# A change to a kernel

A Trainium2 kernel in raw Bass. Each change is traced through the code before it is run; then its result is given, and at the end why.

## The inputs

From the reference program:

~~~python
kernel_name = 'mk_macaron_d1_jaxref_r8_33ab12'
_drawn_inputs = setup_inputs
def setup_inputs(seed: int=0):
    np.random.seed(seed)
    _w = jnp.asarray
    def _L0_attn_setup():
        import jax, jax.numpy as jnp
        import numpy as np
        B, N, D = (4, 512, 128)
        EPS = 1e-05
        key = jax.random.key(seed)
        kx, kq, kk, kv, ka, kg, ko = jax.random.split(key, 7)
        s = D ** (-0.5)
        return {'x': jax.random.normal(kx, (B, N, D), dtype=jnp.float32), 'gamma': jnp.ones((D,), dtype=jnp.float32), 'wq': jax.random.normal(kq, (D, D), dtype=jnp.float32) * s, 'wk': jax.random.normal(kk, (D, D), dtype=jnp.float32) * s, 'wv': jax.random.normal(kv, (D, D), dtype=jnp.float32) * s, 'wa': jax.random.normal(ka, (D, 2 * D), dtype=jnp.float32) * s, 'wg': jax.random.normal(kg, (D, D), dtype=jnp.float32) * s, 'wo': jax.random.normal(ko, (D, D), dtype=jnp.float32) * s}
    _L0_attn_in = _L0_attn_setup()
    def _L0_ffn_setup():
        import jax, jax.numpy as jnp
        import numpy as np
        BLOCK = 16
        _GRID = jnp.array([0.0, 0.5, 1.0, 1.5, 2.0, 3.0, 4.0, 6.0], dtype=jnp.float32)
        _MID = jnp.array([0.25, 0.75, 1.25, 1.75, 2.5, 3.5, 5.0], dtype=jnp.float32)
        def fp4_quant_dequant(x):
            shape = x.shape
            xb = x.reshape(shape[:-1] + (shape[-1] // BLOCK, BLOCK))
            scale = jnp.max(jnp.abs(xb), axis=-1, keepdims=True) / 6.0
            scale = jnp.maximum(scale, jnp.float32(1e-12))
            xn = xb / scale
            idx = jnp.searchsorted(_MID, jnp.abs(xn))
            q = _GRID[idx] * jnp.sign(xn) * scale
            return q.reshape(shape)
        def fp4_linear(x, w):
            xq = fp4_quant_dequant(x)
            wq = fp4_quant_dequant(w)
            return jnp.einsum('bsk,nk->bsn', xq, wq)
        key = jax.random.key(seed)
        k1, k2, k3, k4 = jax.random.split(key, 4)
        H, I = (128, 352)
        x = jax.random.normal(k1, (4, 512, H), dtype=jnp.float32)
        w_gate = jax.random.normal(k2, (I, H), dtype=jnp.float32) * 0.02
        w_up = jax.random.normal(k3, (I, H), dtype=jnp.float32) * 0.02
        w_down = jax.random.normal(k4, (H, I), dtype=jnp.float32) * 0.02
        return {'x': x, 'w_gate': w_gate, 'w_up': w_up, 'w_down': w_down}
    _L0_ffn_in = _L0_ffn_setup()
    _d = {'L0_attn_x': _L0_attn_in['x'], 'L0_attn_gamma': _L0_attn_in['gamma'], 'L0_attn_wq': _L0_attn_in['wq'], 'L0_attn_wk': _L0_attn_in['wk'], 'L0_attn_wv': _L0_attn_in['wv'], 'L0_attn_wa': _L0_attn_in['wa'], 'L0_attn_wg': _L0_attn_in['wg'], 'L0_attn_wo': _L0_attn_in['wo'], 'L0_ffn_w_gate': _L0_ffn_in['w_gate'], 'L0_ffn_w_up': _L0_ffn_in['w_up'], 'L0_ffn_w_down': _L0_ffn_in['w_down']}
    _x0 = _d['L0_attn_x']
    _d['L0_attn_x'] = jax.random.normal(jax.random.fold_in(jax.random.key(seed), 1), (8, 256, 128), dtype=_x0.dtype)
    del _x0
    return _d
def setup_inputs(seed=0):
    import zlib
    import numpy as np
    out = dict(_drawn_inputs(seed))
    spreads = {'L0_attn_gamma': (1.0, 0.2)}
    factors = {'L0_ffn_w_gate': 4.936, 'L0_ffn_w_up': 4.626, 'L0_ffn_w_down': 4.722}
    for name, (base, spread) in spreads.items():
        noise = np.random.default_rng([zlib.crc32(name.encode()), seed]).standard_normal(out[name].shape)
        drawn = base * np.exp(spread * noise) if base else spread * noise
        out[name] = jnp.asarray(drawn.astype(out[name].dtype))
    for name, factor in factors.items():
        out[name] = (out[name] * factor).astype(out[name].dtype)
    return out
~~~

## The kernel

This version passes the check below. Parts that the changes do not touch are left out, as marked.

~~~python
from contextlib import ExitStack
import concourse.bass as bass
import numpy as np
from concourse import mybir
ALU = mybir.AluOpType
ACT = mybir.ActivationFunctionType
AX = mybir.AxisListType
F32 = mybir.dt.float32
BF16 = mybir.dt.bfloat16
I32 = mybir.dt.int32
P = 128
BANK = 512
BLOCK = 16
EPS = 1e-5
SIXTH = float(np.float32(1.0 / 6.0))
SCALE_MIN = 1e-12
TIE_DOWN = 1.0 + 2.0 ** -22
SQUARE_SCALE = float(2.0 ** 11 / np.sqrt(6.0))
FOURTH_SCALE = 2 * SQUARE_SCALE
MAGIC = float(2 ** 15 * round(4.0 / 3.0 * 2 ** 22 / 2 ** 15))
TO_INTEGER = float(1.5 * 2 ** 23)
TINY = 1e-18
def wait(eng, sem, value):
    if isinstance(value, int) and value <= 0:
        return
    eng.wait_ge(sem, value)
def macaron(nc, x, gamma, wq, wk, wv, wa, wg, wo, w_gate, w_up, w_down, out):
    B, N, D = x.shape
    I = w_gate.shape[0]
    assert D == P and N == 2 * P
    TILES = B * N // P
    PAIRS = TILES // 2
    PD = 2 * D
    PI = 2 * I
    QC = PD + PI
    QB = QC // BLOCK
    CH = [(c, min(P, I - c)) for c in range(0, I, P)]
    NCH = len(CH)
    GU_COLS = 2 * NCH * D
    W_COLS = GU_COLS + I
    REST = CH[-1][1]
    LOADS = 4
    TL = TILES // LOADS
    CHUNK = BANK
    CHUNKS = B * N // CHUNK
    CHUNK_TILES = CHUNK // P
    AHEAD = 4
    BATCHES = (((0, 1), (1, 1), (2, 2)), ((0, 2), (2, 2)))
    FIRST_ROUND = (0, len(BATCHES[0]) + PAIRS)
    ROUNDS = FIRST_ROUND[1] + len(BATCHES[1]) + PAIRS
    x_v = x.rearrange("b (s p) d -> p (b s) d", p=P)
    out_v = out.rearrange("b (s p) d -> p (b s) d", p=P)
    with ExitStack() as ctx:
        def sb(name, shape, dt=F32):
            return ctx.enter_context(nc.sbuf_tensor(name, shape, dt))
        def sem(name):
            return ctx.enter_context(nc.semaphore(name))
        psum = ctx.enter_context(nc.psum_tensor("psum", [P, 8, BANK], F32))
        x_tok = sb("x_tok", [P, TILES, D])
        ident = sb("ident", [P, P])
# ... lines 61 to 73 left out
        down_T = sb("down_T", [P, NCH, D])
# ... lines 75 to 86 left out
        q_in = sb("q_in", [P, 2, QC])
        q_amax = sb("q_amax", [P, 2, QB])
        q_nscale = sb("q_nscale", [P, 3, QB])
        q_inv = sb("q_inv", [P, 2, QB])
        q_val = sb("q_val", [P, 2, QC])
        q_round = sb("q_round", [P, 2, QC])
        q_fp4 = sb("q_fp4", [P, 2, QC])
        pre_T = sb("pre_T", [P, AHEAD, PD])
        xh_T = sb("xh_T", [P, 2, 2, NCH + 1, P])
        silu = sb("silu", [P, 2, 2, I])
        L = B * N
# ... lines 98 to 115 left out
        GATE, UP, TT, SQ, DN = 0, 1, 3, 5, 7
# ... lines 117 to 119 left out
        A_RI, A_QK, A_VG = (0, 6), (1, 3), (2, 4)
        A_XT = 5
        LOW, HIGH = (3, 4, 0, 1), (5, 6, 2, 7)
        OUT = HIGH
# ... lines 124 to 128 left out
        out_done = sem("out_done")
# ... lines 130 to 146 left out
        stated = sem("stated")
        varied = sem("varied")
        h_pad = sem("h_pad")
        pair_stated = sem("pair_stated")
        pair_varied = sem("pair_varied")
        norm_squared = sem("norm_squared")
        mean_turned = sem("mean_turned")
        norm_ready = sem("norm_ready")
        x_normed = sem("x_normed")
        q_amaxed = sem("q_amaxed")
        q_scaled = sem("q_scaled")
        q_inverse = sem("q_inverse")
        q_valued = sem("q_valued")
        q_squared = sem("q_squared")
        q_added = sem("q_added")
        q_rounded = sem("q_rounded")
        q_fp4ed = sem("q_fp4ed")
        q_turned = sem("q_turned")
        q_T_ready = sem("q_T_ready")
        gate_done = sem("gate_done")
        up_done = sem("up_done")
        silu_ready = sem("silu_ready")
        hid_ready = sem("hid_ready")
        down_ready = sem("down_ready")
        ffn_added = sem("ffn_added")
        a_normed = sem("a_normed")
        a_turned = sem("a_turned")
        a_T_ready = sem("a_T_ready")
        projected = sem("projected")
        a_squared = sem("a_squared")
        real_ready = sem("real_ready")
        qk_copied = sem("qk_copied")
        gate_ready = sem("gate_ready")
        kv_ready = sem("kv_ready")
        side_ready = sem("side_ready")
        radius2_ready = sem("radius2_ready")
        q_gate_ready = sem("q_gate_ready")
        y_half_ready = sem("y_half_ready")
        radius_ready = sem("radius_ready")
        denom_ready = sem("denom_ready")
        log_ready = sem("log_ready")
        recip_ready = sem("recip_ready")
        product_ready = sem("product_ready")
        t0_ready = sem("t0_ready")
        tangent_ready = sem("tangent_ready")
        atan_ready = sem("atan_ready")
        tanh_ready = sem("tanh_ready")
        turn_ready = sem("turn_ready")
        coef_ready = sem("coef_ready")
# ... lines 196 to 201 left out
        sin_ready = sem("sin_ready")
        kv_sined = sem("kv_sined")
        kv_cosined = sem("kv_cosined")
        scanned = sem("scanned")
        sin_back = sem("sin_back")
        cos_back = sem("cos_back")
        y_sum = sem("y_sum")
        y_ready = sem("y_ready")
        attn_out = sem("attn_out")
        attn_added = sem("attn_added")
        def pair_of(f, j):
            return f * PAIRS + j
        def batch(f, b):
            return FIRST_ROUND[f] + b
        def round_of(f, s):
            return FIRST_ROUND[f] + len(BATCHES[f]) + s
        def round_of_x(f, j):
            if j >= AHEAD:
                return round_of(f, j - AHEAD)
            return batch(f, [first <= j < first + n for first, n in BATCHES[f]].index(True))
        def cols_of(s):
            return (0 if s + AHEAD < PAIRS else PD), QC
        def q_slot(f, s):
            return (len(BATCHES[f]) + s) % 2
        def norm_count(f, j):
            return 2 * (j // 2 + 1) + f * 2 * (CHUNKS + PAIRS)
        def blocks(ap):
            return ap.rearrange("p (b k) -> p b k", k=BLOCK)
        def spread(ap, n):
            return ap.unsqueeze(2).to_broadcast([P, n, BLOCK])
        block = ctx.enter_context(nc.Block())
        @block.sync
        def _(sp):
            for n in range(LOADS):
                sp.dma_start(x_tok[:, n * TL:(n + 1) * TL, :], x_v[:, n * TL:(n + 1) * TL, :]).then_inc(x_in[n], 16)
                if n == 0:
                    sp.dma_start(w_raw[:, NCH * D:(2 * NCH - 1) * D].rearrange("p (c k) -> p c k", k=D),
                                 w_up[0:(NCH - 1) * P, :].rearrange("(c p) k -> p c k", p=P)).then_inc(w_in, 16)
                    sp.dma_start(w_raw[0:REST, (2 * NCH - 1) * D:2 * NCH * D], w_up[(NCH - 1) * P:I, :]).then_inc(w_in, 16)
            sp.dma_start(gamma_col[:, :], gamma.rearrange("(p o) -> p o", o=1)).then_inc(gamma_in, 16)
            for n, w in enumerate((wq, wk, wv, wg)):
                sp.dma_start(proj_raw[:, 2 + n, :], w).then_inc(proj_in, 16)
            sp.dma_start(proj_raw[:, 0:2, :], wa.rearrange("k (c n) -> k c n", c=2)).then_inc(proj_in, 16)
            sp.dma_start(wo_sb[:, :], wo).then_inc(proj_in, 16)
            for i in range(PAIRS):
                sp.wait_ge(ffn_added, pair_of(1, i) + 1)
                sp.dma_start(out_v[:, 2 * i:2 * i + 2, :], x_tok[:, 2 * i:2 * i + 2, :]).then_inc(out_done, 16)
            sp.wait_ge(out_done, 16 * PAIRS)
        @block.tensor
        def _(pe):
            def turn_batch(f, b):
                q, (first, n) = batch(f, b), BATCHES[f][b]
                pe.wait_ge(q_fp4ed, q + 1)
                wait(pe, q_T_ready, q)
                if f > 0:
                    pe.wait_ge(y_ready, b + 1)
                for k in range(2 * n):
                    mm = nc.tensor.transpose(psum[:, TT + b % 2, k * P:(k + 1) * P], q_fp4[:, b % 2, k * D:(k + 1) * D],
                                             ident[:, :])
                mm.then_inc(q_turned, 1)
            def turn(f, s):
                q, slot = round_of(f, s), q_slot(f, s)
                carried = s + AHEAD - PAIRS
                pe.wait_ge(q_fp4ed, q + 1)
                pe.wait_ge(q_T_ready, q)
                if f == 0 and carried >= 0:
                    pe.wait_ge(a_normed, 2 * carried + 2)
                    wait(pe, a_T_ready, carried)
                for t in range(2):
                    if f == 0 or carried < 0:
                        nc.tensor.transpose(psum[:, TT + t, NCH * P:(NCH + 1) * P], q_fp4[:, slot, t * D:(t + 1) * D], ident[:, :])
                    for c, (at, n) in enumerate(CH):
                        mm = nc.tensor.transpose(psum[0:n, TT + t, c * P:(c + 1) * P],
                                                 q_fp4[:, slot, PD + t * I + at:PD + t * I + at + n], ident[:, :])
                mm.then_inc(q_turned, 1)
            def x_T(j, t):
                if j < AHEAD:
                    return pre_T[:, j, t * P:(t + 1) * P]
                return xh_T[:, j % 2, t, NCH, :]
            def gate_mm(f, j, t):
                if t == 0:
                    pe.wait_ge(q_T_ready, round_of_x(f, j) + 1)
                    if f > 0 and j == 0:
                        pe.wait_ge(y_ready, 3)
                wait(pe, silu_ready, 2 * pair_of(f, j) + t)
                nc.tensor.matmul(psum[:, GATE, 0:I], x_T(j, t), gate_T[:, :], start=True, stop=True).then_inc(gate_done, 1)
            def up_mm(f, j):
                wait(pe, hid_ready, pair_of(f, j))
                if f > 0 and j == 0:
                    pe.wait_ge(y_ready, 4)
                    pe.wait_ge(attn_added, 3)
                for t in range(2):
                    mm = nc.tensor.matmul(psum[:, UP + t, 0:I], x_T(j, t), up_T[:, :], start=True, stop=True)
                mm.then_inc(up_done, 1)
            def down_mm(f, s):
                pe.wait_ge(q_T_ready, round_of(f, s) + 1)
                wait(pe, ffn_added, pair_of(f, s))
                if f > 0 and s == 0:
                    pe.wait_ge(attn_added, 4)
                for t in range(2):
                    for c, (at, n) in enumerate(CH):
                        mm = nc.tensor.matmul(psum[:, DN, t * D:(t + 1) * D], xh_T[0:n, s % 2, t, c, :], down_T[0:n, c, :],
                                              start=(c == 0), stop=(c == NCH - 1))
                mm.then_inc(down_ready, 1)
            def turn_down_weights():
                pe.wait_ge(w_fp4ed, 2)
                for c, (at, n) in enumerate(CH):
                    mm = nc.tensor.transpose(psum[0:n, DN, c * P:(c + 1) * P],
                                             w_raw[:, GU_COLS + at:GU_COLS + at + n], ident[:, :])
                mm.then_inc(w_turned, 1)
            def turn_a(i):
                pe.wait_ge(a_normed, 2 * i + 2)
                wait(pe, a_T_ready, i)
                for t in range(2):
                    at = (2 * i + t) * D
                    mm = nc.tensor.transpose(psum[:, A_XT, t * P:(t + 1) * P], a_norm[:, at:at + D], ident[:, :])
                mm.then_inc(a_turned, 1)
            def project(i):
                slot = i % 2
                pe.wait_ge(a_T_ready, i + 1)
                if i == 0:
                    pe.wait_ge(proj_ready, 1)
                    pe.wait_ge(hid_ready, PAIRS)
                    pe.wait_ge(silu_ready, 2 * PAIRS)
                if i == 1:
# ... lines 327 to 337 left out
            def project_out(c):
                pe.wait_ge(y_ready, c + 1)
                pe.wait_ge(scanned, 2 * c + 2)
                for t in range(CHUNK_TILES):
                    at = c * CHUNK + t * P
                    mm = nc.tensor.matmul(psum[:, OUT[c], t * D:(t + 1) * D], y_out[:, at:at + P], wo_sb[:, :],
                                          start=True, stop=True)
                mm.then_inc(attn_out, 1)
            def ffn_step(f, s):
                if s + 3 < PAIRS:
                    up_mm(f, s + 3)
                turn(f, s)
                if s + 3 < PAIRS:
                    gate_mm(f, s + 3, 1)
                down_mm(f, s)
                if s + 4 < PAIRS:
                    gate_mm(f, s + 4, 0)
            def turn_weights(m):
                for c, (at, n) in enumerate(CH):
                    mm = nc.tensor.transpose(psum[:, (GATE, UP)[m], at:at + n],
                                             w_raw[0:n, (m * NCH + c) * D:(m * NCH + c + 1) * D], ident[0:n, 0:n])
                mm.then_inc(w_turned, 1)
            pe.wait_ge(ident_ready, 1)
            pe.wait_ge(w_valued, 1)
# ... lines 362 to 390 left out
            down_mm(0, PAIRS - 1)
            for i in range(1, PAIRS):
                project(i)
                if i + 3 < PAIRS:
                    turn_a(i + 3)
            pe.wait_ge(kv_ready, PAIRS)
            pe.wait_ge(gate_ready, PAIRS)
            pe.wait_ge(qk_copied, PAIRS)
            project_out(0)
            project_out(1)
            turn_batch(1, 0)
            project_out(2)
            gate_mm(1, 0, 0)
            project_out(3)
            gate_mm(1, 0, 1)
            up_mm(1, 0)
            gate_mm(1, 1, 0)
            gate_mm(1, 1, 1)
            up_mm(1, 1)
            turn_batch(1, 1)
            gate_mm(1, 2, 0)
            up_mm(1, 2)
            gate_mm(1, 2, 1)
            gate_mm(1, 3, 0)
            for s in range(PAIRS):
                ffn_step(1, s)
        @block.scalar
        def _(act):
            def square_weights(n, a, b):
                act.wait_ge(w_valued, n)
                nc.scalar.activation(w_sq[:, a:b], w_raw[:, a:b], ACT.Square, scale=SQUARE_SCALE).then_inc(w_squared, 1)
            def turned_weights(m):
                act.wait_ge(w_turned, m + 1)
                nc.scalar.copy((gate_T, up_T)[m][:, :], psum[:, (GATE, UP)[m], 0:I]).then_inc(w_ready, 1)
            def down_weights():
                act.wait_ge(w_turned, 3)
                nc.scalar.copy(down_T[:, 0:NCH - 1, :], psum[:, DN, 0:(NCH - 1) * P].rearrange("p (c n) -> p c n", n=D)
                               ).then_inc(w_ready, 1)
                nc.scalar.copy(down_T[0:REST, NCH - 1, :], psum[0:REST, DN, (NCH - 1) * P:NCH * P]).then_inc(w_ready, 1)
            def norm_x(f, j, slot, at):
                act.wait_ge(norm_ready, norm_count(f, j))
                for t in range(2):
                    tile = 2 * j + t
                    nc.scalar.activation(q_in[:, slot, at + t * D:at + (t + 1) * D], x_tok[:, tile, :], ACT.Identity,
                                         scale=norm_scale[:, tile:tile + 1], bias=norm_shift[:, tile:tile + 1]
                                         ).then_inc(x_normed, 1)
            def square_batch(f, b):
                q, n = batch(f, b), BATCHES[f][b][1] * PD
                act.wait_ge(q_valued, q + 1)
                wait(act, q_rounded, q - 1)
                if f > 0:
                    act.wait_ge(attn_added, b + 1)
                nc.scalar.activation(sq_ps[:, b % 2 * CHUNK:b % 2 * CHUNK + n], q_val[:, b % 2, 0:n], ACT.Square,
                                     scale=FOURTH_SCALE).then_inc(q_squared, 1)
            def square(f, s):
                q, (lo, hi) = round_of(f, s), cols_of(s)
                act.wait_ge(q_valued, q + 1)
                act.wait_ge(q_rounded, q)
                nc.scalar.activation(sq_ps[:, lo:hi], q_val[:, q_slot(f, s), lo:hi], ACT.Square,
                                     scale=FOURTH_SCALE).then_inc(q_squared, 1)
            def copy_batch(f, b):
                first, n = BATCHES[f][b]
                act.wait_ge(q_turned, batch(f, b) + 1)
                nc.scalar.copy(pre_T[:, first:first + n, :].rearrange("p j n -> p (j n)"), psum[:, TT + b % 2, 0:n * PD]
                               ).then_inc(q_T_ready, 1)
            def copy(f, s):
                act.wait_ge(q_turned, round_of(f, s) + 1)
                n = NCH + 1 if s + AHEAD < PAIRS else NCH
                nc.scalar.copy(xh_T[:, s % 2, :, 0:n, :].rearrange("p t c k -> p t (c k)"), psum[:, TT:TT + 2, 0:n * P]
                               ).then_inc(q_T_ready, 1)
            def silu_gate(f, j, t):
                act.wait_ge(gate_done, 2 * pair_of(f, j) + t + 1)
                wait(act, hid_ready, pair_of(f, j) - 1)
                nc.scalar.activation(silu[:, j % 2, t, :], psum[:, GATE, 0:I], ACT.Silu).then_inc(silu_ready, 1)
            def norm_a(i):
                act.wait_ge(norm_ready, 2 * (CHUNKS + i + 1))
                slot = q_slot(0, PAIRS - AHEAD + i)
                for t in range(2):
                    tile = 2 * i + t
                    out = q_fp4[:, slot, t * D:(t + 1) * D] if i < AHEAD else a_norm[:, tile * D:(tile + 1) * D]
                    nc.scalar.activation(out, x_tok[:, tile, :], ACT.Identity, scale=norm_scale[:, tile:tile + 1],
                                         bias=norm_shift[:, tile:tile + 1]).then_inc(a_normed, 1)
            def copy_a(i):
                if i < AHEAD:
                    act.wait_ge(q_turned, round_of(0, PAIRS - AHEAD + i) + 1)
                    turned = psum[:, TT:TT + 2, NCH * P:(NCH + 1) * P]
                else:
                    act.wait_ge(a_turned, i - AHEAD + 1)
                    wait(act, projected, i - AHEAD + 1)
                    turned = psum[:, A_XT, 0:PD].rearrange("p (t k) -> p t k", t=2)
                nc.scalar.copy(a_T[:, i % AHEAD, :].rearrange("p (t k) -> p t k", t=2), turned).then_inc(a_T_ready, 1)
            def take(i):
                slot = i % 2
                act.wait_ge(projected, i + 1)
                wait(act, kv_ready, i - 1)
                wait(act, q_gate_ready, i - 1)
                wait(act, radius2_ready, i - 1)
                nc.scalar.copy(qk[:, slot, :, :].rearrange("p h n -> p (h n)"), psum[:, A_QK[slot], :]).then_inc(qk_copied, 1)
                nc.scalar.activation(a_sq[:, slot, :, :].rearrange("p h n -> p (h n)"), psum[:, A_RI[slot], :],
                                     ACT.Square).then_inc(a_squared, 1)
                nc.scalar.activation(gate[:, slot, :], psum[:, A_VG[slot], N:2 * N], ACT.Silu).then_inc(gate_ready, 1)
            def norm_later(f, s):
                if s + AHEAD < PAIRS:
                    norm_x(f, s + AHEAD, q_slot(f, s), 0)
            def ffn_step(f, s):
                copy(f, s)
                if f == 0 and s + AHEAD >= PAIRS:
                    copy_a(s + AHEAD - PAIRS)
                if s + 3 < PAIRS:
                    silu_gate(f, s + 3, 1)
                if s + 4 < PAIRS:
                    silu_gate(f, s + 4, 0)
                if f == 0 and 0 <= s + AHEAD + 1 - PAIRS < AHEAD:
                    norm_a(s + AHEAD + 1 - PAIRS)
                if s + 2 < PAIRS:
                    square(f, s + 2)
# ... lines 507 to 567 left out
            for c in range(CHUNKS):
                act.wait_ge(log_ready, c + 1)
                nc.scalar.activation(psum[:, LOW[c], :], psum[:, LOW[c], :], ACT.Exp, scale=-1.0).then_inc(recip_ready, 1)
            for c in range(CHUNKS):
                at = slice(c * CHUNK, (c + 1) * CHUNK)
                low, high = psum[:, LOW[c], :], psum[:, HIGH[c], :]
                act.wait_ge(tangent_ready, c + 1)
                nc.scalar.activation(low, tangent[:, at], ACT.Arctan, scale=-2.0).then_inc(atan_ready, 1)
                act.wait_ge(denom_ready, c + 1)
                nc.scalar.activation(high, high, ACT.Tanh, scale=0.5).then_inc(tanh_ready, 1)
                act.wait_ge(atan_ready, c + 1)
                nc.scalar.activation(low, low, ACT.Copy, scale=float(1.0 / np.pi)).then_inc(turn_ready, 1)
            nc.scalar.activation(warm[:, :], half_pi[:, :], ACT.Silu)
            for c in range(CHUNKS):
                at = slice(c * CHUNK, (c + 1) * CHUNK)
                act.wait_ge(frac_ready, c + 1)
                nc.scalar.activation(cosine[:, at], turns[:, at], ACT.Abs).then_inc(abs_ready, 1)
                nc.scalar.activation(sine[:, at], turns[:, at], ACT.Sin, scale=float(2 * np.pi)).then_inc(sin_ready, 1)
                act.wait_ge(abs_ready, c + 1)
                nc.scalar.activation(psum[:, LOW[c], :], cosine[:, at], ACT.Sin, scale=float(-2 * np.pi),
                                     bias=half_pi[:, 0:1]).then_inc(cos_ready, 1)
            norm_x(1, 0, 0, 0)
            norm_x(1, 1, 0, PD)
            square_batch(1, 0)
            copy_batch(1, 0)
            norm_x(1, 2, 1, 0)
            norm_x(1, 3, 1, PD)
            silu_gate(1, 0, 0)
            silu_gate(1, 0, 1)
            square_batch(1, 1)
            silu_gate(1, 1, 0)
            silu_gate(1, 1, 1)
            norm_later(1, 0)
            copy_batch(1, 1)
            norm_later(1, 1)
            silu_gate(1, 2, 0)
            square(1, 0)
            silu_gate(1, 2, 1)
            norm_later(1, 2)
            silu_gate(1, 3, 0)
            square(1, 1)
            norm_later(1, 3)
            for s in range(PAIRS):
                ffn_step(1, s)
        @block.gpsimd
        def _(pool):
            def layer_norm_scale(f, c):
                n = CHUNK_TILES
                at = slice(c * n, (c + 1) * n)
                turned = f * CHUNKS + c + 1
                count = turned + f * PAIRS
                pool.wait_ge(varied, turned * n)
                nc.gpsimd.tensor_scalar(norm_sq[:, at], mean_var[:, at, 1], EPS, None, ALU.add).then_inc(norm_squared, 1)
                nc.gpsimd.tensor_scalar(norm_shift[:, at], mean_var[:, at, 0], -1.0, None, ALU.mult).then_inc(mean_turned, 1)
                pool.wait_ge(norm_squared, count)
                nc.gpsimd.tensor_tensor(norm_scale[:, at], norm_sq[:, at], minus_half[:, 0:n], ALU.pow).then_inc(norm_ready, 1)
                pool.wait_ge(mean_turned, count)
                pool.wait_ge(norm_ready, 2 * count - 1)
                nc.gpsimd.tensor_tensor(norm_shift[:, at], norm_shift[:, at], norm_scale[:, at], ALU.mult
                                        ).then_inc(norm_ready, 1)
            def value(q, slot, lo, hi):
                n = (hi - lo) // BLOCK
                pool.wait_ge(q_inverse, q + 1)
                nc.gpsimd.tensor_tensor(blocks(q_val[:, slot, lo:hi]), blocks(q_in[:, slot, lo:hi]),
                                        spread(q_inv[:, slot, lo // BLOCK:hi // BLOCK], n), ALU.mult).then_inc(q_valued, 1)
            def fp4(q, slot, lo, hi):
                n = (hi - lo) // BLOCK
                pool.wait_ge(q_rounded, q + 1)
                pool.wait_ge(q_scaled, 2 * q + 2)
                wait(pool, q_turned, q - 1)
                nc.gpsimd.tensor_tensor(blocks(q_fp4[:, slot, lo:hi]), blocks(q_round[:, slot, lo:hi]),
                                        spread(q_nscale[:, q % 3, lo // BLOCK:hi // BLOCK], n), ALU.mult).then_inc(q_fp4ed, 1)
            def attn_norm_scale(i):
                at = slice(2 * i, 2 * i + 2)
                pool.wait_ge(pair_varied, 2 * i + 2)
                nc.gpsimd.tensor_scalar(pair_sq[:, i, :], pair_mean_var[:, i, :, 1], D + EPS, EPS * EPS,
                                        ALU.mult, ALU.add).then_inc(norm_squared, 1)
                nc.gpsimd.tensor_scalar(norm_shift[:, at], pair_mean_var[:, i, :, 0], -1.0, None, ALU.mult
                                        ).then_inc(mean_turned, 1)
                pool.wait_ge(norm_squared, CHUNKS + i + 1)
                nc.gpsimd.tensor_tensor(norm_scale[:, at], pair_sq[:, i, :], minus_half[:, 0:2], ALU.pow
                                        ).then_inc(norm_ready, 1)
                pool.wait_ge(mean_turned, CHUNKS + i + 1)
                pool.wait_ge(norm_ready, 2 * (CHUNKS + i) + 1)
                nc.gpsimd.tensor_tensor(norm_shift[:, at], norm_shift[:, at], norm_scale[:, at], ALU.mult
                                        ).then_inc(norm_ready, 1)
            def value_batch(f, b):
                value(batch(f, b), b % 2, 0, BATCHES[f][b][1] * PD)
            def fp4_batch(f, b):
                fp4(batch(f, b), b % 2, 0, BATCHES[f][b][1] * PD)
            def ffn_step(f, d):
                if d < PAIRS:
                    value(round_of(f, d), q_slot(f, d), *cols_of(d))
                if 1 <= d <= PAIRS:
                    fp4(round_of(f, d - 1), q_slot(f, d - 1), *cols_of(d - 1))
                if f == 0 and 4 <= d:
                    attn_norm_scale(d - 4)
            nc.gpsimd.memset(warm[:, :], 0.0).then_inc(warm_zero, 1)
            nc.gpsimd.memset(ident[:, :], 0.0).then_inc(ident_zero, 1)
            nc.gpsimd.memset(minus_half[:, :], -0.5).then_inc(consts, 1)
            nc.gpsimd.memset(half_pi[:, :], float(np.pi / 2)).then_inc(consts, 1)
            nc.gpsimd.memset(tiny[:, :], TINY).then_inc(consts, 1)
            nc.gpsimd.memset(zeros[:, :], 0.0).then_inc(consts, 1)
            pool.wait_ge(ident_zero, 1)
            nc.gpsimd.affine_select(out=ident[:, :], in_=ident[:, :], compare_op=ALU.not_equal, fill=1.0,
                                    base=0, pattern=[[-1, P]], channel_multiplier=1).then_inc(ident_ready, 1)
            pool.wait_ge(consts, 1)
            layer_norm_scale(0, 0)
            value_batch(0, 0)
# ... lines 677 to 679 left out
            fp4_batch(0, 1)
            pool.wait_ge(gamma_in, 16)
            nc.gpsimd.tensor_scalar(gamma_s[:, :], gamma_col[:, :], float(np.float32(np.sqrt(D))), None, ALU.mult
                                    ).then_inc(gamma_ready, 1)
# ... lines 684 to 690 left out
            def products(i):
                at, slot = slice(i * N, (i + 1) * N), i % 2
                pool.wait_ge(a_squared, i + 1)
                nc.gpsimd.tensor_tensor(radius[:, at], a_sq[:, slot, 0, :], a_sq[:, slot, 1, :], ALU.add
                                        ).then_inc(radius2_ready, 1)
                pool.wait_ge(qk_copied, i + 1)
                pool.wait_ge(gate_ready, i + 1)
                nc.gpsimd.tensor_tensor(q_gate[:, at], qk[:, slot, 0, :], gate[:, slot, :], ALU.mult
                                        ).then_inc(q_gate_ready, 1)
# ... lines 700 to 704 left out
            def sine_kv(c):
                at = slice(c * CHUNK, (c + 1) * CHUNK)
                pool.wait_ge(sin_ready, c + 1)
                pool.wait_ge(tangent_ready, c + 1)
                nc.gpsimd.tensor_tensor(y_half[:, at], kv[:, at], sine[:, at], ALU.mult).then_inc(kv_sined, 1)
            def sine_back(c):
                at = slice(c * CHUNK, (c + 1) * CHUNK)
                pool.wait_ge(scanned, 2 * c + 1)
                nc.gpsimd.tensor_tensor(y_half[:, at], sine[:, at], tangent[:, at], ALU.mult).then_inc(sin_back, 1)
            sine_kv(0)
            sine_kv(1)
            sine_back(0)
            sine_kv(2)
            sine_back(1)
            sine_kv(3)
            layer_norm_scale(1, 0)
            sine_back(2)
            sine_back(3)
            value_batch(1, 0)
            layer_norm_scale(1, 1)
            fp4_batch(1, 0)
            value_batch(1, 1)
            layer_norm_scale(1, 2)
            fp4_batch(1, 1)
            ffn_step(1, 0)
            layer_norm_scale(1, 3)
            for d in range(1, PAIRS + 1):
                ffn_step(1, d)
        @block.vector
        def _(dve):
            nc.vector.memset(psum[REST:P, TT:TT + 2, (NCH - 1) * P:NCH * P], 0.0).then_inc(h_pad, 1)
            nc.vector.memset(w_raw[REST:P, (NCH - 1) * D:NCH * D], 0.0).then_inc(w_pad, 1)
            nc.vector.memset(w_raw[REST:P, (2 * NCH - 1) * D:2 * NCH * D], 0.0).then_inc(w_pad, 1)
            def chunk_stats(f, c):
                done = f * CHUNKS + c
                wait(dve, varied, done * CHUNK_TILES)
                for t in range(CHUNK_TILES):
                    nc.vector.bn_stats(stats[:, t, :], x_tok[:, c * CHUNK_TILES + t, :]).then_inc(stated, 1)
                for t in range(CHUNK_TILES):
                    dve.wait_ge(stated, done * CHUNK_TILES + t + 1)
                    nc.vector.bn_aggr(mean_var[:, c * CHUNK_TILES + t, :], stats[:, t, :]).then_inc(varied, 1)
            def block_amax(amax, src):
                return nc.vector.tensor_reduce(amax, blocks(src), AX.X, ALU.max, apply_absolute_value=True)
            def round_add(out, sq, val, magic):
                return nc.vector.scalar_tensor_tensor(out=out, in0=sq, scalar=magic, in1=val, op0=ALU.add, op1=ALU.add)
            def round_subtract(out, sq, magic):
                return nc.vector.scalar_tensor_tensor(out=out, in0=sq, scalar=magic, in1=out, op0=ALU.add, op1=ALU.subtract)
            def scales(q, slot, lo, hi):
                a, b = lo // BLOCK, hi // BLOCK
                if lo < PD:
                    dve.wait_ge(x_normed, scales.x_tiles[q])
                block_amax(q_amax[:, slot, a:b], q_in[:, slot, lo:hi]).then_inc(q_amaxed, 1)
                dve.wait_ge(q_amaxed, q + 1)
                nc.vector.tensor_scalar(q_inv[:, slot, a:b], q_amax[:, slot, a:b], 4 * SIXTH * TIE_DOWN,
                                        4 * SCALE_MIN * TIE_DOWN, ALU.mult, ALU.max).then_inc(q_scaled, 1)
                wait(dve, q_fp4ed, q - 2)
                nc.vector.tensor_scalar(q_nscale[:, q % 3, a:b], q_amax[:, slot, a:b], -4 * SIXTH, -4 * SCALE_MIN,
                                        ALU.mult, ALU.min).then_inc(q_scaled, 1)
                dve.wait_ge(q_scaled, 2 * q + 1)
                nc.vector.reciprocal(q_inv[:, slot, a:b], q_inv[:, slot, a:b]).then_inc(q_inverse, 1)
            scales.x_tiles = {}
            for f in range(2):
# ... lines 767 to 770 left out
            def rounding(q, slot, lo, hi, sq):
                dve.wait_ge(q_squared, q + 1)
                wait(dve, q_fp4ed, q - 1)
                round_add(q_round[:, slot, lo:hi], sq, q_val[:, slot, lo:hi], MAGIC / 4).then_inc(q_added, 1)
                dve.wait_ge(q_added, q + 1)
                round_subtract(q_round[:, slot, lo:hi], sq, MAGIC / 4).then_inc(q_rounded, 1)
            def batch_scales(f, b):
                scales(batch(f, b), b % 2, 0, BATCHES[f][b][1] * PD)
            def batch_rounding(f, b):
                n = BATCHES[f][b][1] * PD
                rounding(batch(f, b), b % 2, 0, n, sq_ps[:, b % 2 * CHUNK:b % 2 * CHUNK + n])
            def hidden(f, j):
                dve.wait_ge(silu_ready, 2 * pair_of(f, j) + 2)
                dve.wait_ge(up_done, pair_of(f, j) + 1)
                nc.vector.tensor_tensor(q_in[:, q_slot(f, j), PD:QC].rearrange("p (t n) -> p t n", t=2), silu[:, j % 2, :, :], up_ps,
                                        ALU.mult).then_inc(hid_ready, 1)
            def leave(f, j):
                at = x_tok[:, 2 * j:2 * j + 2, :]
                dve.wait_ge(down_ready, pair_of(f, j) + 1)
                nc.vector.scalar_tensor_tensor(out=at, in0=down_ps, scalar=0.5, in1=at, op0=ALU.mult, op1=ALU.add
                                               ).then_inc(ffn_added, 1)
            def attn_stats(i):
                dve.wait_ge(ffn_added, i + 1)
                for t in range(2):
                    nc.vector.bn_stats(stats[:, t, :], x_tok[:, 2 * i + t, :]).then_inc(pair_stated, 1)
                for t in range(2):
                    dve.wait_ge(pair_stated, 2 * i + t + 1)
                    nc.vector.bn_aggr(pair_mean_var[:, i, t, :], stats[:, t, :]).then_inc(pair_varied, 1)
            def after_hidden(f, d):
                if d < PAIRS:
                    dve.wait_ge(hid_ready, pair_of(f, d) + 1)
                    scales(round_of(f, d), q_slot(f, d), *cols_of(d))
                if d >= 3:
                    leave(f, d - 3)
                if 1 <= d <= PAIRS:
                    lo, hi = cols_of(d - 1)
                    rounding(round_of(f, d - 1), q_slot(f, d - 1), lo, hi, sq_ps[:, lo:hi])
                if f == 0 and d >= 3:
                    attn_stats(d - 3)
            def ffn_step(f, d):
                if d < PAIRS:
                    hidden(f, d)
                after_hidden(f, d)
# ... lines 814 to 816 left out
                def w_amax_scale():
                    block_amax(amax, w).then_inc(w_amaxed, 1)
                    dve.wait_ge(w_amaxed, n)
                    nc.vector.tensor_scalar(nscale, amax, -SIXTH, -SCALE_MIN, ALU.mult, ALU.min).then_inc(w_scaled, 1)
                    nc.vector.tensor_scalar(inv, amax, SIXTH * TIE_DOWN, SCALE_MIN * TIE_DOWN, ALU.mult, ALU.max
                                            ).then_inc(w_scaled, 1)
                    dve.wait_ge(w_scaled, 2 * n)
                    nc.vector.reciprocal(inv, inv).then_inc(w_inverse, 1)
                def w_value():
                    dve.wait_ge(w_inverse, n)
                    nc.vector.tensor_tensor(blocks(w), blocks(w), spread(inv, bb - ba), ALU.mult).then_inc(w_valued, 1)
                def w_add():
                    dve.wait_ge(w_squared, n)
                    round_add(w_round[:, a:b], w_sq[:, a:b], w, MAGIC).then_inc(w_added, 1)
                def w_subtract():
                    dve.wait_ge(w_added, n)
                    round_subtract(w_round[:, a:b], w_sq[:, a:b], MAGIC).then_inc(w_rounded, 1)
                def w_fp4():
                    dve.wait_ge(w_rounded, n)
                    nc.vector.tensor_tensor(blocks(w), blocks(w_round[:, a:b]), spread(nscale, bb - ba), ALU.mult
                                            ).then_inc(w_fp4ed, 1)
# ... lines 838 to 910 left out
            for c in range(CHUNKS):
# ... lines 912 to 920 left out
                nc.vector.scalar_tensor_tensor(out=high, in0=high, scalar=1.0, in1=side[:, at],
                                               op0=ALU.add, op1=ALU.mult).then_inc(coef_ready, 1)
                dve.wait_ge(whole_ready, c + 1)
                nc.vector.tensor_tensor(turns[:, at], tangent[:, at], low, ALU.subtract).then_inc(frac_ready, 1)
                dve.wait_ge(coef_ready, c + 1)
                nc.vector.memset(high.rearrange("p (b n) -> p b n", n=N)[:, :, 0:1], 0.0).then_inc(coef_cut, 1)
            def cosine_kv(c):
                at = slice(c * CHUNK, (c + 1) * CHUNK)
                dve.wait_ge(cos_ready, c + 1)
                nc.vector.tensor_tensor(denom[:, at], kv[:, at], psum[:, LOW[c], :], ALU.mult).then_inc(kv_cosined, 1)
            def scans(c):
                at = slice(c * CHUNK, (c + 1) * CHUNK)
                dve.wait_ge(coef_cut, c + 1)
                dve.wait_ge(kv_sined, c + 1)
                nc.vector.tensor_tensor_scan(tangent[:, at], psum[:, HIGH[c], :], y_half[:, at], 0.0, ALU.mult, ALU.add
                                             ).then_inc(scanned, 1)
                dve.wait_ge(kv_cosined, c + 1)
                nc.vector.tensor_tensor_scan(recip[:, at], psum[:, HIGH[c], :], denom[:, at], 0.0, ALU.mult, ALU.add
                                             ).then_inc(scanned, 1)
            def recombine(c):
                at = slice(c * CHUNK, (c + 1) * CHUNK)
                low = psum[:, LOW[c], :]
                dve.wait_ge(scanned, 2 * c + 2)
                dve.wait_ge(kv_cosined, c + 1)
                nc.vector.tensor_tensor(low, low, recip[:, at], ALU.mult).then_inc(cos_back, 1)
                dve.wait_ge(cos_back, c + 1)
                dve.wait_ge(sin_back, c + 1)
                nc.vector.tensor_tensor(low, low, y_half[:, at], ALU.add).then_inc(y_sum, 1)
                dve.wait_ge(y_sum, c + 1)
                nc.vector.tensor_tensor(y_out[:, at], low, q_gate[:, at], ALU.mult).then_inc(y_ready, 1)
            def add_attn(c):
                at = slice(c * CHUNK_TILES, (c + 1) * CHUNK_TILES)
                dve.wait_ge(attn_out, c + 1)
                nc.vector.tensor_tensor(x_tok[:, at, :].rearrange("p t d -> p (t d)"),
                                        psum[:, OUT[c], :],
                                        x_tok[:, at, :].rearrange("p t d -> p (t d)"), ALU.add).then_inc(attn_added, 1)
                dve.wait_ge(attn_added, c + 1)
                chunk_stats(1, c)
            dve.wait_ge(q_gate_ready, PAIRS)
            cosine_kv(0)
            scans(0)
            cosine_kv(1)
            scans(1)
            recombine(0)
            cosine_kv(2)
            scans(2)
            add_attn(0)
            recombine(1)
            cosine_kv(3)
            scans(3)
            batch_scales(1, 0)
            add_attn(1)
            batch_rounding(1, 0)
            recombine(2)
            recombine(3)
            batch_scales(1, 1)
            add_attn(2)
            batch_rounding(1, 1)
            hidden(1, 0)
            add_attn(3)
            after_hidden(1, 0)
            for d in range(1, PAIRS + 3):
                ffn_step(1, d)
_INS = ["L0_attn_x", "L0_attn_gamma", "L0_attn_wq", "L0_attn_wk", "L0_attn_wv", "L0_attn_wa", "L0_attn_wg", "L0_attn_wo",
        "L0_ffn_w_gate", "L0_ffn_w_up", "L0_ffn_w_down"]
_OUTS = [((8, 256, 128), "float32")]
def kernel(**inputs):
    import numpy as _np
    import concourse.bacc as _bacc
    from concourse import mybir as _mybir
    from concourse.bass_utils import run_bass_kernel_spmd as _run
    nc = _bacc.Bacc("TRN2", target_bir_lowering=False, num_devices=1)
    arrays, args = {}, []
    for name in _INS:
        a = _np.ascontiguousarray(inputs[name])
        arrays[f"in_{name}_dram"] = a
        args.append(nc.dram_tensor(f"in_{name}_dram", a.shape, _mybir.dt.from_np(a.dtype), kind="ExternalInput").ap())
    for i, (shape, dtype) in enumerate(_OUTS):
        dt = _mybir.dt.from_np(_np.dtype(dtype))
        args.append(nc.dram_tensor(f"out_{i}_dram", shape, dt, kind="ExternalOutput").ap())
    macaron(nc, *args)
    r = _run(nc, [arrays], core_ids=[0])
    return r.results[0]["out_0_dram"]
~~~

## The check

Each version is built for the chip and then run in the instruction-level simulator with its race detector on. The run must end, and the outputs must be finite and agree with the reference within bounds. A version can fail by a data race, a semaphore race, a deadlock, NaN or inf, wrong values, a read of memory that it has not written, or a refusal by the build. The simulator fills memory that was never written with NaN and refuses most reads of bytes that still belong to an earlier tile.

## Change 1, to the kernel above

~~~diff
--- before.py
+++ after.py
@@ -168,6 +168,15 @@
         silu_ready = sem("silu_ready")
         hid_ready = sem("hid_ready")
         down_ready = sem("down_ready")
+        last_valued = sem("last_valued")
+        last_squared = sem("last_squared")
+        last_added = sem("last_added")
+        last_rounded = sem("last_rounded")
+        last_fp4ed = sem("last_fp4ed")
+        last_turned = sem("last_turned")
+        last_T_ready = sem("last_T_ready")
+        last_down = sem("last_down")
+        last_out = sem("last_out")
         ffn_added = sem("ffn_added")
         a_normed = sem("a_normed")
         a_turned = sem("a_turned")
@@ -223,6 +232,13 @@
             return (0 if s + AHEAD < PAIRS else PD), QC
         def q_slot(f, s):
             return (len(BATCHES[f]) + s) % 2
+        LAST = PAIRS - 1
+        LAST_ROUND = round_of(1, LAST)
+        LAST_SLOT = q_slot(1, LAST)
+        last_sq = [psum[:, UP + t, 0:I].bitcast(I32) for t in range(2)]
+        LAST_DN = (GATE, TT)
+        def last_cols(t):
+            return slice(PD + t * I, PD + (t + 1) * I)
         def norm_count(f, j):
             return 2 * (j // 2 + 1) + f * 2 * (CHUNKS + PAIRS)
         def blocks(ap):
@@ -243,10 +259,12 @@
                 sp.dma_start(proj_raw[:, 2 + n, :], w).then_inc(proj_in, 16)
             sp.dma_start(proj_raw[:, 0:2, :], wa.rearrange("k (c n) -> k c n", c=2)).then_inc(proj_in, 16)
             sp.dma_start(wo_sb[:, :], wo).then_inc(proj_in, 16)
-            for i in range(PAIRS):
+            for i in range(LAST):
                 sp.wait_ge(ffn_added, pair_of(1, i) + 1)
                 sp.dma_start(out_v[:, 2 * i:2 * i + 2, :], x_tok[:, 2 * i:2 * i + 2, :]).then_inc(out_done, 16)
-            sp.wait_ge(out_done, 16 * PAIRS)
+            sp.wait_ge(last_out, 1)
+            sp.dma_start(out_v[:, 2 * LAST, :], x_tok[:, 2 * LAST, :]).then_inc(out_done, 16)
+            sp.wait_ge(out_done, 16 * (PAIRS + 1))
         @block.tensor
         def _(pe):
             def turn_batch(f, b):
@@ -412,8 +430,27 @@
             up_mm(1, 2)
             gate_mm(1, 2, 1)
             gate_mm(1, 3, 0)
-            for s in range(PAIRS):
+            for s in range(LAST - 1):
                 ffn_step(1, s)
+            def turn_last(t):
+                pe.wait_ge(last_fp4ed, t + 1)
+                pe.wait_ge(q_rounded, LAST_ROUND)
+                for c, (at, n) in enumerate(CH):
+                    mm = nc.tensor.transpose(psum[0:n, SQ + t, c * P:(c + 1) * P],
+                                             q_fp4[:, LAST_SLOT, PD + t * I + at:PD + t * I + at + n], ident[:, :])
+                mm.then_inc(last_turned, 1)
+            turn(1, LAST - 1)
+            turn_last(0)
+            down_mm(1, LAST - 1)
+            turn_last(1)
+            pe.wait_ge(silu_ready, 4 * PAIRS)
+            pe.wait_ge(q_T_ready, LAST_ROUND)
+            for t in range(2):
+                pe.wait_ge(last_T_ready, t + 1)
+                for c, (at, n) in enumerate(CH):
+                    mm = nc.tensor.matmul(psum[:, LAST_DN[t], 0:D], xh_T[0:n, LAST % 2, t, c, :], down_T[0:n, c, :],
+                                          start=(c == 0), stop=(c == NCH - 1))
+                mm.then_inc(last_down, 1)
         @block.scalar
         def _(act):
             def square_weights(n, a, b):
@@ -607,8 +644,22 @@
             silu_gate(1, 3, 0)
             square(1, 1)
             norm_later(1, 3)
-            for s in range(PAIRS):
+            for s in range(LAST - 2):
                 ffn_step(1, s)
+            copy(1, LAST - 2)
+            act.wait_ge(hid_ready, 2 * PAIRS)
+            for t in range(2):
+                act.wait_ge(last_valued, t + 1)
+                nc.scalar.activation(last_sq[t], q_val[:, LAST_SLOT, last_cols(t)], ACT.Square,
+                                     scale=FOURTH_SCALE).then_inc(last_squared, 1)
+            copy(1, LAST - 1)
+            act.wait_ge(down_ready, 2 * PAIRS - 2)
+            for t in range(2):
+                act.wait_ge(last_turned, t + 1)
+                nc.scalar.copy(xh_T[:, LAST % 2, t, 0:NCH, :].rearrange("p c k -> p (c k)"), psum[:, SQ + t, 0:NCH * P]
+                               ).then_inc(last_T_ready, 1)
+            act.wait_ge(last_out, 2)
+            act.dma_start(out_v[:, 2 * LAST + 1, :], x_tok[:, 2 * LAST + 1, :]).then_inc(out_done, 16)
         @block.gpsimd
         def _(pool):
             def layer_norm_scale(f, c):
@@ -728,8 +779,23 @@
             fp4_batch(1, 1)
             ffn_step(1, 0)
             layer_norm_scale(1, 3)
-            for d in range(1, PAIRS + 1):
+            for d in range(1, LAST):
                 ffn_step(1, d)
+            pool.wait_ge(q_inverse, LAST_ROUND + 1)
+            n = I // BLOCK
+            for t in range(2):
+                at = last_cols(t)
+                nc.gpsimd.tensor_tensor(blocks(q_val[:, LAST_SLOT, at]), blocks(q_in[:, LAST_SLOT, at]),
+                                        spread(q_inv[:, LAST_SLOT, at.start // BLOCK:at.stop // BLOCK], n), ALU.mult
+                                        ).then_inc(last_valued, 1)
+            fp4(LAST_ROUND - 1, q_slot(1, LAST - 1), *cols_of(LAST - 1))
+            pool.wait_ge(q_turned, LAST_ROUND - 1)
+            for t in range(2):
+                at = last_cols(t)
+                pool.wait_ge(last_rounded, t + 1)
+                nc.gpsimd.tensor_tensor(blocks(q_fp4[:, LAST_SLOT, at]), blocks(q_round[:, LAST_SLOT, at]),
+                                        spread(q_nscale[:, LAST_ROUND % 3, at.start // BLOCK:at.stop // BLOCK], n), ALU.mult
+                                        ).then_inc(last_fp4ed, 1)
         @block.vector
         def _(dve):
             nc.vector.memset(psum[REST:P, TT:TT + 2, (NCH - 1) * P:NCH * P], 0.0).then_inc(h_pad, 1)
@@ -979,8 +1045,22 @@
             hidden(1, 0)
             add_attn(3)
             after_hidden(1, 0)
-            for d in range(1, PAIRS + 3):
+            for d in range(1, PAIRS):
                 ffn_step(1, d)
+            leave(1, LAST - 2)
+            dve.wait_ge(q_fp4ed, LAST_ROUND - 1)
+            for t in range(2):
+                at = last_cols(t)
+                dve.wait_ge(last_squared, t + 1)
+                round_add(q_round[:, LAST_SLOT, at], last_sq[t], q_val[:, LAST_SLOT, at], MAGIC / 4).then_inc(last_added, 1)
+                dve.wait_ge(last_added, t + 1)
+                round_subtract(q_round[:, LAST_SLOT, at], last_sq[t], MAGIC / 4).then_inc(last_rounded, 1)
+            leave(1, LAST - 1)
+            for t in range(2):
+                at = x_tok[:, 2 * LAST + t, :]
+                dve.wait_ge(last_down, t + 1)
+                nc.vector.scalar_tensor_tensor(out=at, in0=psum[:, LAST_DN[t], 0:D], scalar=0.5, in1=at, op0=ALU.mult, op1=ALU.add
+                                               ).then_inc(last_out, 1)
 _INS = ["L0_attn_x", "L0_attn_gamma", "L0_attn_wq", "L0_attn_wk", "L0_attn_wv", "L0_attn_wa", "L0_attn_wg", "L0_attn_wo",
         "L0_ffn_w_gate", "L0_ffn_w_up", "L0_ffn_w_down"]
 _OUTS = [((8, 256, 128), "float32")]
~~~

### Trace

**Step 1. Hunks, in order.**
- Nine semaphores, `last_valued` to `last_out`.
- Names: `LAST`, `LAST_ROUND`, `LAST_SLOT`, `last_sq` (banks UP+t), `LAST_DN` (banks GATE and TT), `last_cols(t)`.
- SP: seven pair stores, then tile 14 after `last_out` 1; `out_done` target 16*(PAIRS+1).
- PE: `ffn_step(1, 0..5)`, `turn(1,6)`, `turn_last(0)`, `down_mm(1,6)`, `turn_last(1)`, two split down products.
- ACT: steps 0..4, `copy(1,5)`, two squares, `copy(1,6)`, two copies from SQ+t into `xh_T`, a store of tile 15.
- Pool: steps 1..6, two split values, `fp4` of round 19, two split fp4 products.
- DVE: steps 1..7, `leave(1,5)`, two split roundings, `leave(1,6)`, two final adds.

**Step 2. Constants.** PAIRS=8, PD=256, I=352, QC=960, NCH=3 with widths 128, 128, 96. FIRST_ROUND[1]=3+8=11, so `round_of(1,s)`=13+s. LAST=7, LAST_ROUND=20, LAST_SLOT=(2+7)%2=1; s=6 has slot 0. `last_cols` gives 256:608 and 608:960, or blocks 16:38 and 38:60, 22 each, matching `n = I // BLOCK`. Both `cols_of(6)` and the old `cols_of(7)` are 256:960, so no columns are lost.

**Step 3. Counters that lose an increment.** `q_valued`, `q_squared`, `q_added`, `q_rounded`, `q_fp4ed`, `q_turned` and `q_T_ready` now end at 20, not 21, and `down_ready` and `ffn_added` at 15, not 16; `q_inverse` still reaches 21 because `scales(20)` stays in DVE's d=7. Remaining largest waits: `q_rounded` 20 in `turn_last`, `q_T_ready` 20 in `down_mm(1,6)` and before the last products, `q_fp4ed` 20 in `turn(1,6)`, `q_turned` 20 in `copy(1,6)`. All are reachable. `hid_ready` reaches 16 and `silu_ready` 32, equal to `2 * PAIRS` and `4 * PAIRS`. `out_done` totals (7+1+1)*16=144, exactly the final wait, so no subset of stores can meet it.

**Step 4. Is there a cycle at the tail?** ACT step 4 issues `silu_gate(1,7,1)` and `square(1,6)`; then `copy(1,5)` needs `q_turned` 19 from PE's step 5, whose `q_fp4ed` 19 is Pool's d=6. DVE d=7 runs `hidden(7)`, `scales(20)`, `leave(4)`, `rounding(19)`; it needs `down_ready` 13 and `q_squared` 20, both issued before ACT's new waits.

Pool then meets `q_inverse` 21 and makes both values; ACT squares them. Pool's `fp4(19)` needs `q_rounded` 20, already due, and lets PE `turn(1,6)` run. `copy(1,6)` follows the squares on ACT, with no dependence on PE's `turn_last`. DVE's `leave(5)` needs `down_ready` 14, from PE's step 5, and then rounds; Pool makes `last_fp4ed` 1; PE does `turn_last(0)`, then `down_mm(1,6)`, which needs `q_T_ready` 20 and `ffn_added` 14. `leave(1,6)` comes after both roundings on DVE, so `turn_last(1)` cannot depend on it. No cycle.

**Step 5. Do the squares in banks 1 and 2 collide?** PE's `up_mm(1,7)` wrote them, DVE's `hidden(7)` read them. `act.wait_ge(hid_ready, 2 * PAIRS)` covers both, since `hidden` waited on `up_done`. No later `up_mm` exists. While DVE reads bank 1, ACT writes bank 2; the Trainium skill's PSUM page keeps different banks free of collisions. Each DVE read waits `last_squared` t+1.

**Step 6. Slots reused in SBUF.** `q_val` slot 1 was read by round 18's square and `round_add`. DVE waited `q_added` 19 before moving on to `scales(20)`, so `q_inverse` 21 covers both. `q_round` slot 1 was read by `fp4(18)`: `dve.wait_ge(q_fp4ed, LAST_ROUND - 1)` is 19, enough. `q_fp4` slot 1 was read by `turn(1,5)`: `pool.wait_ge(q_turned, LAST_ROUND - 1)` is 19, enough. `xh_T` slot 1 was read by `down_mm(1,5)`: ACT's `down_ready` 14 names it exactly.

**Step 7. Is `q_nscale[:, 2]` ready when Pool reads it?** The old `fp4` waits `q_scaled` 2q+2, here 42. The split version drops that. `q_inverse` does not name it either, but the reciprocal that raises it to 21 comes after the scale write on DVE. The read also waits for `last_rounded`, whose increment comes from a DVE instruction several places after the scale write. The engine is a strict FIFO, by the Trainium skill's TensorE page; its VectorE warning concerns a consumer that begins without a semaphore, and this consumer has one from a later completion. The page does not spell out DVE completion order. The reciprocal's wait for 2q+1, with two unseparated increments in flight, is sound only if DVE increments arrive in issue order. On that order the scale write precedes `last_rounded`. This is the thinnest order in the change; a residual risk stays.

**Step 8. The transposes in SQ banks and their pad rows.** Bank 5+t was last used by round 19: ACT square, DVE rounding. `pe.wait_ge(q_rounded, LAST_ROUND)` closes both. The third chunk writes only rows 0:96, while ACT copies `psum[:, SQ + t, 0:NCH * P]` on all 128 rows. `h_pad` zeroed TT, not SQ. Are rows 96:128, columns 256:384 written? `square(1,6)` wrote flat columns 256:960 on every partition: bank 5 columns 256:511 and bank 6 columns 0:447. The definition of `sq_ps` is left out, but its 512-column batch halves and the `attn_added` waits against OUT banks 5 and 6 agree with this. The bytes are thus written, and ordered through `q_squared`, `q_rounded`, `last_turned`.

As fp32 they may be integer bit patterns; (4096/√6·1.5)² is about 6.3 million, below 2^23, hence finite subnormals. The first two transposes clear bits there, not data. The product reads `xh_T[0:n, ...]` with n=96, so the stale rows never enter a sum.

**Step 9. Final products.** Bank 0's last reader is ACT's silu (`silu_ready` 32); bank 3's is `copy(1,6)` (`q_T_ready` 20). Each group sits alone in its bank with `start=(c == 0)`. DVE reading bank 0 overlaps PE writing bank 3, different banks. `last_T_ready` and `last_down` order both ends. The added formula is the half-scaled sum of `leave`, tile 14+t matching token half t.

**Step 10. Stores and operands.** SP waits `last_out` 1 for tile 14, ACT `last_out` 2 for tile 15; the tiles are disjoint. Pool touches only SBUF. PSUM writes are four-byte, and each DVE instruction has one PSUM input. Nine semaphores are a small addition.

**Step 11. Weighing.** Counts, banks and slots close. The riskiest new access is Pool's read of `q_nscale[:, LAST_ROUND % 3]`, carried by `pool.wait_ge(last_rounded, t + 1)` and DVE's issue-order completion. The pad rows are harmless. The forecast is a pass, with a data race as the main alternative.

Verdict before the run: it passes the check (chance of passing: 84 in 100).

### Result

The version passed the check. It also gave the right result on a Trainium2 chip.

## Why change 1 passed

A near version failed with a data race:

~~~text
PsumBankConflict: PSUM bank conflict (core 0): DVE READ(psum) and the earlier Activation WRITE(psum) both use PSUM bank 2, partitions 0-31, and nothing orders them: the earlier instruction is Activation instruction #200 and engine DVE is only synchronized with Activation instructions through #199.
Prior Instruction I-1139 : ACT Activation wait:S[last_valued]>=2 out=[dt.int32@psum_set+1120:[[4096, 128], [1, 352]]] in=[dt.float32@q_val_set+1568:[[1920, 128], [1, 352]], 0, 1672.1849977399831, 0] func=ActivationFunctionType.Square  update:S[last_squared]++1
[cut]
~~~

From that version to this one:

~~~diff
--- before.py
+++ after.py
@@ -236,5 +236,5 @@
         LAST_ROUND = round_of(1, LAST)
         LAST_SLOT = q_slot(1, LAST)
-        last_sq = psum[:, UP:UP + 2, :].rearrange("p b n -> p (b n)").bitcast(I32)
+        last_sq = [psum[:, UP + t, 0:I].bitcast(I32) for t in range(2)]
         LAST_DN = (GATE, TT)
         def last_cols(t):
@@ -651,5 +651,5 @@
             for t in range(2):
                 act.wait_ge(last_valued, t + 1)
-                nc.scalar.activation(last_sq[:, last_cols(t)], q_val[:, LAST_SLOT, last_cols(t)], ACT.Square,
+                nc.scalar.activation(last_sq[t], q_val[:, LAST_SLOT, last_cols(t)], ACT.Square,
                                      scale=FOURTH_SCALE).then_inc(last_squared, 1)
             copy(1, LAST - 1)
@@ -1053,7 +1053,7 @@
                 at = last_cols(t)
                 dve.wait_ge(last_squared, t + 1)
-                round_add(q_round[:, LAST_SLOT, at], last_sq[:, at], q_val[:, LAST_SLOT, at], MAGIC / 4).then_inc(last_added, 1)
+                round_add(q_round[:, LAST_SLOT, at], last_sq[t], q_val[:, LAST_SLOT, at], MAGIC / 4).then_inc(last_added, 1)
                 dve.wait_ge(last_added, t + 1)
-                round_subtract(q_round[:, LAST_SLOT, at], last_sq[:, at], MAGIC / 4).then_inc(last_rounded, 1)
+                round_subtract(q_round[:, LAST_SLOT, at], last_sq[t], MAGIC / 4).then_inc(last_rounded, 1)
             leave(1, LAST - 1)
             for t in range(2):
~~~

The easiest place to break is the overlap between ACT's second square and DVE's first rounding. ACT issues both squares back to back, so DVE holds only `last_squared` 1 while ACT writes half 1. `last_sq = [psum[:, UP + t, 0:I].bitcast(I32) for t in range(2)]` gives half 0 bank 1 and half 1 bank 2.

The near version sliced a flat view of both banks by `last_cols(t)`. Half 0, columns 256:608, ran 96 columns into bank 2. Half 1, 608:960, lay wholly in bank 2. The message's ACT output `psum_set+1120` is 512 + 608, which is bank 2, column 96. DVE was synchronized through ACT instruction #199, likely the first square. The message does not print the DVE instruction; likely it is `round_add` or `round_subtract` of half 0. The columns are disjoint; the bank is not.

The deciding rule is in the message and on the Trainium skill's PSUM page: two engines unordered on one bank and quadrant collide, whatever the columns.

The kernel before also used a flat square, `sq_ps[:, lo:hi]`. There one instruction covered the range, DVE waited `q_squared`, and the next square waited `act.wait_ge(q_rounded, q)`.

The trace in hindsight. Step 5 decided it: it set DVE's read of bank 1 against ACT's write of bank 2, exactly the pair that the near version put in one bank. Recounted and agreeing: 144 for `out_done`, rounds 13+s, `down_ready` 14, waits 41 and 42 for `q_scaled`, and a largest square of about 6.3 million, below 2^23.

Step 8 rests on the left-out definition of `sq_ps`. Step 7's doubt over `q_nscale[:, 2]` is settled for the checker, which accepted DVE's completion order. The chip gave the right result, which supports that order there without proving it.

To carry over. When one PSUM operation is split into pieces that two engines pipeline, compute each piece's bank range; disjoint columns are not enough if a piece crosses into the bank of the next.
